# Pacing of the layer-0 gate/up weight loads on the sync queue

A Trainium2 kernel in raw Bass, reviewed for correctness before it was run.

## The reference

~~~python
import numpy as np
import jax
import jax.numpy as jnp
def _softmax(x, axis=-1):
    return jax.nn.softmax(x, axis=axis)
def _gelu(x):
    return jax.nn.gelu(x, approximate=True)
def _silu(x):
    return jax.nn.silu(x)
def _sigmoid(x):
    return jax.nn.sigmoid(x)
def _layernorm(x, axis=-1, eps=1e-05):
    m = jnp.mean(x, axis=axis, keepdims=True)
    v = jnp.var(x, axis=axis, keepdims=True)
    return (x - m) / jnp.sqrt(v + eps)
def _scatter_add(tgt, idx, src, axis=0):
    return tgt.at[idx].add(src)
def _segment_sum(src, seg, n):
    return jax.ops.segment_sum(src, seg, n)
kernel_name = 'mk_flamingo_gated_d2_seqx_r8_5a30d8'
def setup_inputs(seed: int=0):
    np.random.seed(seed)
    _w = jnp.asarray
    def _rec_inputs():
        import jax
        import jax.numpy as jnp
        _rk = jax.random.key(seed)
        x = 7.22e-05 + 1 * jax.random.normal(jax.random.fold_in(_rk, 1), (4, 256, 256), jnp.float32)
        _lenS = 256 - jax.random.randint(jax.random.fold_in(_rk, 7), (4,), 0, max(1, 256 // 4) + 1, jnp.int32)
        _lenS2 = 256 - jax.random.randint(jax.random.fold_in(_rk, 8), (4,), 0, max(1, 256 // 4) + 1, jnp.int32)
        _ctx_2048P = jax.random.normal(jax.random.fold_in(_rk, 11), (4, 16, 256), jnp.float32)
        _ctx_2048c = jax.random.dirichlet(jax.random.fold_in(_rk, 511), 0.3 * jnp.ones((16,), jnp.float32), (4, 256))
        _ctx_2048t = jnp.einsum('bsk,bkd->bsd', _ctx_2048c, _ctx_2048P)
        _ctx_2048t = _ctx_2048t * jax.lax.rsqrt(jnp.mean(jnp.square(_ctx_2048t)) + 1e-12) * 0.953939
        ctx_2048 = -0.000514642 + 1.00011 * (_ctx_2048t + 0.3 * jax.random.normal(jax.random.fold_in(_rk, 611), (4, 256, 256), jnp.float32))
        _g = jax.random.normal(jax.random.fold_in(_rk, 9001), (2, 2), jnp.float32)
        _g = jnp.sign(_g) * jnp.maximum(jnp.abs(_g), 1.0) + (_g == 0) * 1.0
        g_xattn = _g[0]
        g_ffn = _g[1]
        return (x, ctx_2048, g_xattn, g_ffn)
    x, ctx_2048, g_xattn, g_ffn = _rec_inputs()
    def _L0_xattn_setup():
        import jax, jax.numpy as jnp
        import numpy as np
        D_MODEL = 256
        NUM_HEADS = 16
        HEAD_DIM = D_MODEL // NUM_HEADS
        def _fq_sym(x, axis):
            s = jnp.max(jnp.abs(x), axis=axis, keepdims=True) / 127.0
            s = jnp.maximum(s, 1e-08)
            q = jnp.clip(jnp.round(x / s), -127.0, 127.0) * s
            return x + jax.lax.stop_gradient(q - x)
        def _fq_unsigned(x, axis):
            s = jnp.max(x, axis=axis, keepdims=True) / 255.0
            s = jnp.maximum(s, 1e-08)
            q = jnp.clip(jnp.round(x / s), 0.0, 255.0) * s
            return x + jax.lax.stop_gradient(q - x)
        key = jax.random.key(seed)
        ks = jax.random.split(key, 8)
        B, N, M, C = (2, 256, 64, D_MODEL)
        return {'x': jax.random.normal(ks[0], (B, N, C), jnp.float32), 'cond': jax.random.normal(ks[1], (B, M, C), jnp.float32), 'Wq': jax.random.normal(ks[2], (C, C), jnp.float32) * 0.02, 'bq': jnp.zeros((C,), jnp.float32), 'Wkv': jax.random.normal(ks[3], (C, 2 * C), jnp.float32) * 0.02, 'bkv': jnp.zeros((2 * C,), jnp.float32), 'Wp': jax.random.normal(ks[4], (C, C), jnp.float32) * 0.02, 'bp': jnp.zeros((C,), jnp.float32)}
    _L0_xattn_all = _L0_xattn_setup()
    _L0_xattn_in = {k: v for k, v in _L0_xattn_all.items() if k in ('Wq', 'bq', 'Wkv', 'bkv', 'Wp', 'bp')}
    del _L0_xattn_all
    def _L0_ffn_setup():
        import jax, jax.numpy as jnp
        import numpy as np
        E = 32
        D = 256
        I = 176
        NG = 8
        TKG = 4
        TOPK = 8
        SCALE = 2.5
        SI = I * 2
        def _route(x, router_weight, e_bias):
            T = x.shape[0]
            scores = jax.nn.sigmoid(x @ router_weight.T)
            sfc = scores + e_bias[None, :]
            grp = sfc.reshape(T, NG, E // NG)
            top2, _ = jax.lax.top_k(grp, 2)
            group_scores = top2.sum(-1)
            _, gidx = jax.lax.top_k(group_scores, TKG)
            gmask = jnp.zeros((T, NG), sfc.dtype).at[jnp.arange(T)[:, None], gidx].set(1.0)
            smask = jnp.repeat(gmask, E // NG, axis=1)
            masked = jnp.where(smask > 0, sfc, 0.0)
            _, topk_idx = jax.lax.top_k(masked, TOPK)
            topk_w = jnp.take_along_axis(scores, topk_idx, axis=1)
            topk_w = topk_w / (topk_w.sum(-1, keepdims=True) + 1e-20)
            topk_w = topk_w * SCALE
            combine = jnp.zeros((T, E), scores.dtype).at[jnp.arange(T)[:, None], topk_idx].add(topk_w)
            return combine
        key = jax.random.key(seed)
        ks = jax.random.split(key, 8)
        s = 0.02
        return {'hidden_states': jax.random.normal(ks[0], (2, 256, D), jnp.float32), 'router_weight': jax.random.normal(ks[1], (E, D), jnp.float32) * s, 'e_bias': jnp.zeros((E,), jnp.float32), 'Wg': jax.random.normal(ks[2], (E, I, D), jnp.float32) * s, 'Wu': jax.random.normal(ks[3], (E, I, D), jnp.float32) * s, 'Wd': jax.random.normal(ks[4], (E, D, I), jnp.float32) * s, 'sWg': jax.random.normal(ks[5], (SI, D), jnp.float32) * s, 'sWu': jax.random.normal(ks[6], (SI, D), jnp.float32) * s, 'sWd': jax.random.normal(ks[7], (D, SI), jnp.float32) * s}
    _L0_ffn_all = _L0_ffn_setup()
    _L0_ffn_in = {k: v for k, v in _L0_ffn_all.items() if k in ('router_weight', 'e_bias', 'Wg', 'Wu', 'Wd', 'sWg', 'sWu', 'sWd')}
    del _L0_ffn_all
    def _L1_xattn_setup():
        import jax, jax.numpy as jnp
        import numpy as np
        N_HEAD = 8
        key = jax.random.key(seed)
        k1, k2, k3 = jax.random.split(key, 3)
        b, d, m = (4, 128, 256)
        c, n = (128, 256)
        q = jax.random.normal(k1, (b, d, m), dtype=jnp.float32)
        k = jax.random.normal(k2, (d // d * b, d, n), dtype=jnp.float32).reshape(b, d, n)
        v = jax.random.normal(k3, (b, c, n), dtype=jnp.float32)
        return {'q': q, 'k': k, 'v': v}
    _L1_xattn_all = _L1_xattn_setup()
    _L1_xattn_in = {k: v for k, v in _L1_xattn_all.items() if k in ()}
    del _L1_xattn_all
    def _L1_ffn_setup():
        import jax, jax.numpy as jnp
        import numpy as np
        HID = 256
        N_EXP = 32
        F_EXP = 96
        TOP_K = 6
        F_SH = 192
        B, S = (1, 128)
        key = jax.random.key(seed)
        ks = jax.random.split(key, 8)
        s = 0.02
        return {'hidden_states': jax.random.normal(ks[0], (B, S, HID), dtype=jnp.float32), 'gate_w': jax.random.normal(ks[1], (HID, N_EXP), dtype=jnp.float32) * s, 'wg': jax.random.normal(ks[2], (N_EXP, HID, F_EXP), dtype=jnp.float32) * s, 'wu': jax.random.normal(ks[3], (N_EXP, HID, F_EXP), dtype=jnp.float32) * s, 'wd': jax.random.normal(ks[4], (N_EXP, F_EXP, HID), dtype=jnp.float32) * s, 'sg': jax.random.normal(ks[5], (HID, F_SH), dtype=jnp.float32) * s, 'su': jax.random.normal(ks[6], (HID, F_SH), dtype=jnp.float32) * s, 'sd': jax.random.normal(ks[7], (F_SH, HID), dtype=jnp.float32) * s}
    _L1_ffn_all = _L1_ffn_setup()
    _L1_ffn_in = {k: v for k, v in _L1_ffn_all.items() if k in ('gate_w', 'wg', 'wu', 'wd', 'sg', 'su', 'sd')}
    del _L1_ffn_all
    return {'x': x, 'ctx_2048': ctx_2048, 'g_xattn': g_xattn, 'g_ffn': g_ffn, 'L0_xattn_Wq': _L0_xattn_in['Wq'], 'L0_xattn_bq': _L0_xattn_in['bq'], 'L0_xattn_Wkv': _L0_xattn_in['Wkv'], 'L0_xattn_bkv': _L0_xattn_in['bkv'], 'L0_xattn_Wp': _L0_xattn_in['Wp'], 'L0_xattn_bp': _L0_xattn_in['bp'], 'L0_ffn_router_weight': _L0_ffn_in['router_weight'], 'L0_ffn_e_bias': _L0_ffn_in['e_bias'], 'L0_ffn_Wg': _L0_ffn_in['Wg'], 'L0_ffn_Wu': _L0_ffn_in['Wu'], 'L0_ffn_Wd': _L0_ffn_in['Wd'], 'L0_ffn_sWg': _L0_ffn_in['sWg'], 'L0_ffn_sWu': _L0_ffn_in['sWu'], 'L0_ffn_sWd': _L0_ffn_in['sWd'], 'L1_ffn_gate_w': _L1_ffn_in['gate_w'], 'L1_ffn_wg': _L1_ffn_in['wg'], 'L1_ffn_wu': _L1_ffn_in['wu'], 'L1_ffn_wd': _L1_ffn_in['wd'], 'L1_ffn_sg': _L1_ffn_in['sg'], 'L1_ffn_su': _L1_ffn_in['su'], 'L1_ffn_sd': _L1_ffn_in['sd']}
def reference(x, ctx_2048, g_xattn, g_ffn, L0_xattn_Wq, L0_xattn_bq, L0_xattn_Wkv, L0_xattn_bkv, L0_xattn_Wp, L0_xattn_bp, L0_ffn_router_weight, L0_ffn_e_bias, L0_ffn_Wg, L0_ffn_Wu, L0_ffn_Wd, L0_ffn_sWg, L0_ffn_sWu, L0_ffn_sWd, L1_ffn_gate_w, L1_ffn_wg, L1_ffn_wu, L1_ffn_wd, L1_ffn_sg, L1_ffn_su, L1_ffn_sd):
    import jax
    import jax.numpy as jnp
    def _L0_xattn_ref(x, cond, Wq, bq, Wkv, bkv, Wp, bp):
        import jax, jax.numpy as jnp
        import numpy as np
        D_MODEL = 256
        NUM_HEADS = 16
        HEAD_DIM = D_MODEL // NUM_HEADS
        def _fq_sym(x, axis):
            s = jnp.max(jnp.abs(x), axis=axis, keepdims=True) / 127.0
            s = jnp.maximum(s, 1e-08)
            q = jnp.clip(jnp.round(x / s), -127.0, 127.0) * s
            return x + jax.lax.stop_gradient(q - x)
        def _fq_unsigned(x, axis):
            s = jnp.max(x, axis=axis, keepdims=True) / 255.0
            s = jnp.maximum(s, 1e-08)
            q = jnp.clip(jnp.round(x / s), 0.0, 255.0) * s
            return x + jax.lax.stop_gradient(q - x)
        B, N, C = x.shape
        H, hd = (NUM_HEADS, HEAD_DIM)
        q = (x @ Wq + bq).reshape(1, B * N, H, hd)
        kv = (cond @ Wkv + bkv).reshape(1, -1, 2, H, hd)
        k, v = (kv[:, :, 0], kv[:, :, 1])
        scale = 1.0 / np.sqrt(hd).astype(np.float32)
        q = jnp.transpose(q * scale, (0, 2, 1, 3))
        k = jnp.transpose(k, (0, 2, 1, 3))
        v = jnp.transpose(v, (0, 2, 1, 3))
        q = _fq_sym(q, axis=-1)
        k = _fq_sym(k, axis=-1)
        v = _fq_sym(v, axis=2)
        attn = jnp.einsum('bhqd,bhkd->bhqk', q, k)
        attn = jax.nn.softmax(attn.astype(jnp.float32), axis=-1)
        attn = _fq_unsigned(attn, axis=-1)
        out = jnp.einsum('bhqk,bhkd->bhqd', attn, v)
        out = jnp.transpose(out, (0, 2, 1, 3)).reshape(B, N, C)
        return out @ Wp + bp
    def _L0_ffn_ref(hidden_states, router_weight, e_bias, Wg, Wu, Wd, sWg, sWu, sWd):
        import jax, jax.numpy as jnp
        import numpy as np
        E = 32
        D = 256
        I = 176
        NG = 8
        TKG = 4
        TOPK = 8
        SCALE = 2.5
        SI = I * 2
        def _route(x, router_weight, e_bias):
            T = x.shape[0]
            scores = jax.nn.sigmoid(x @ router_weight.T)
            sfc = scores + e_bias[None, :]
            grp = sfc.reshape(T, NG, E // NG)
            top2, _ = jax.lax.top_k(grp, 2)
            group_scores = top2.sum(-1)
            _, gidx = jax.lax.top_k(group_scores, TKG)
            gmask = jnp.zeros((T, NG), sfc.dtype).at[jnp.arange(T)[:, None], gidx].set(1.0)
            smask = jnp.repeat(gmask, E // NG, axis=1)
            masked = jnp.where(smask > 0, sfc, 0.0)
            _, topk_idx = jax.lax.top_k(masked, TOPK)
            topk_w = jnp.take_along_axis(scores, topk_idx, axis=1)
            topk_w = topk_w / (topk_w.sum(-1, keepdims=True) + 1e-20)
            topk_w = topk_w * SCALE
            combine = jnp.zeros((T, E), scores.dtype).at[jnp.arange(T)[:, None], topk_idx].add(topk_w)
            return combine
        orig = hidden_states.shape
        x = hidden_states.reshape(-1, orig[-1])
        combine = _route(x, router_weight, e_bias)
        def body(acc, ws):
            wg, wu, wd, cw = ws
            h = jax.nn.silu(x @ wg.T) * (x @ wu.T)
            return (acc + cw[:, None] * (h @ wd.T), None)
        acc, _ = jax.lax.scan(body, jnp.zeros_like(x), (Wg, Wu, Wd, combine.T))
        shared = jax.nn.silu(x @ sWg.T) * (x @ sWu.T) @ sWd.T
        return (acc + shared).reshape(orig)
    def _L1_xattn_ref(q, k, v):
        import jax, jax.numpy as jnp
        import numpy as np
        N_HEAD = 8
        b, d, m = q.shape
        c = v.shape[1]
        h = N_HEAD
        qh = q.reshape(b * h, d // h, m)
        kh = k.reshape(b * h, d // h, -1)
        vh = v.reshape(b * h, c // h, -1)
        scale = 1.0 / jnp.sqrt(jnp.asarray(d // h, dtype=q.dtype))
        qk = jnp.einsum('bdm,bdn->bmn', qh, kh) * scale
        sm = jax.nn.softmax(qk, axis=-1)
        ret = jnp.einsum('bmn,bcn->bcm', sm, vh)
        return ret.reshape(b, c, m)
    def _L1_ffn_ref(hidden_states, gate_w, wg, wu, wd, sg, su, sd):
        import jax, jax.numpy as jnp
        import numpy as np
        HID = 256
        N_EXP = 32
        F_EXP = 96
        TOP_K = 6
        F_SH = 192
        B, S = (1, 128)
        orig_shape = hidden_states.shape
        x = hidden_states.reshape(-1, HID)
        scores = jax.nn.sigmoid(x @ gate_w)
        topk_w, topk_i = jax.lax.top_k(scores, TOP_K)
        topk_w = topk_w / (jnp.sum(topk_w, axis=-1, keepdims=True) + 1e-20)
        combine = jnp.sum(jax.nn.one_hot(topk_i, N_EXP, dtype=topk_w.dtype) * topk_w[..., None], axis=1)
        g = jnp.einsum('td,edf->tef', x, wg)
        u = jnp.einsum('td,edf->tef', x, wu)
        act = jax.nn.silu(g) * u
        routed = jnp.einsum('tef,efd,te->td', act, wd, combine)
        routed = routed.reshape(orig_shape)
        shared = jax.nn.silu(hidden_states @ sg) * (hidden_states @ su) @ sd
        return routed + shared
    x = x + jnp.tanh(g_xattn[0]) * _L0_xattn_ref(_layernorm(x, axis=-1), ctx_2048, L0_xattn_Wq, L0_xattn_bq, L0_xattn_Wkv, L0_xattn_bkv, L0_xattn_Wp, L0_xattn_bp)
    x = x + jnp.tanh(g_ffn[0]) * _L0_ffn_ref(_layernorm(x, axis=-1), L0_ffn_router_weight, L0_ffn_e_bias, L0_ffn_Wg, L0_ffn_Wu, L0_ffn_Wd, L0_ffn_sWg, L0_ffn_sWu, L0_ffn_sWd)
    x = x + jnp.tanh(g_xattn[1]) * _L1_xattn_ref(_layernorm(x, axis=-1), ctx_2048, ctx_2048)
    x = x + jnp.tanh(g_ffn[1]) * _L1_ffn_ref(_layernorm(x, axis=-1), L1_ffn_gate_w, L1_ffn_wg, L1_ffn_wu, L1_ffn_wd, L1_ffn_sg, L1_ffn_su, L1_ffn_sd)
    return x
_drawn_inputs = setup_inputs
def setup_inputs(seed=0):
    import zlib
    import numpy as np
    out = dict(_drawn_inputs(seed))
    spreads = {'g_ffn': (-1.0, 0.6),
     'L0_xattn_bq': (0.0, 0.8),
     'L0_xattn_bkv': (0.0, 0.492),
     'L0_xattn_bp': (0.0, 0.1),
     'L0_ffn_e_bias': (0.0, 0.8)}
    factors = {'L0_xattn_Wq': 8.0,
     'L0_xattn_Wkv': 4.787,
     'L0_xattn_Wp': 2.947,
     'L0_ffn_router_weight': 8.0,
     'L0_ffn_Wg': 6.052,
     'L0_ffn_Wu': 5.98,
     'L0_ffn_Wd': 5.976,
     'L0_ffn_sWg': 3.82,
     'L0_ffn_sWu': 3.779,
     'L0_ffn_sWd': 3.784,
     'L1_ffn_gate_w': 8.0,
     'L1_ffn_wg': 8.0,
     'L1_ffn_wu': 8.0,
     'L1_ffn_wd': 8.0,
     'L1_ffn_sg': 4.225,
     'L1_ffn_su': 4.144,
     'L1_ffn_sd': 4.159}
    for name, (base, spread) in spreads.items():
        noise = np.random.default_rng([zlib.crc32(name.encode()), seed]).standard_normal(out[name].shape)
        drawn = base * np.exp(spread * noise) if base else spread * noise
        out[name] = jnp.asarray(drawn.astype(out[name].dtype))
    for name, factor in factors.items():
        out[name] = (out[name] * factor).astype(out[name].dtype)
    return out
~~~

## The kernel before

This version passed the check below.

Parts that the change does not touch are left out, as marked.

~~~python
from contextlib import ExitStack
import concourse.bass as bass
from concourse import mybir
F32 = mybir.dt.float32
F16 = mybir.dt.float16
BF16 = mybir.dt.bfloat16
I32 = mybir.dt.int32
U32 = mybir.dt.uint32
ALU = mybir.AluOpType
ACT = mybir.ActivationFunctionType
AX = mybir.AxisListType
P = 128
T = 1024
NT = T // P
D = 256
KD = D // P
BANK = 512
NH = T // BANK
HEADS0, HD0 = 16, 16
Q_PARTS = (0, 0, 0, 1, 1, 1, 2, 2)
K_PARTS = (0, 1, 2, 0, 1, 2, 0, 1)
PAIRS = len(Q_PARTS)
assert PAIRS * HD0 == P and set(zip(Q_PARTS, K_PARTS)) == {(i, j) for i in range(3) for j in range(3)} - {(2, 2)}
K_SLOTS = 5
ROUND = 1.5 * 2.0 ** 23
LIFT = 1024.0
P_RING, PT_RING, LAG = 4, 4, 4
S_RING = 3
TH = NT // 2
HT = T // 2
QMAX, PMAX = 127.0, 255.0
SMIN = 1e-8
BATCH, SEQ = 4, 256
HEADS1, HD1 = 8, 32
SCALE1 = HD1 ** -0.5
PER_TILE = P // HD1
PAIRS1 = NT * PER_TILE // 2
A1_RING = 4
EXPERTS = 32
ROWS = P // EXPERTS
GROUPS, GTOP = 8, 4
TOP = (8, 6)
BLOCKS = tuple((T * k + EXPERTS * (P - 1)) // P for k in TOP)
ROW = D + 2 * EXPERTS
SEG = T
BIG = 3.0e38
EPS = 1e-5
# ... lines 48 to 55 left out
def build(nc, a):
    ctx = ExitStack()
    with ctx:
        def sb(name, shape, dt=F32, stack=ctx):
            return stack.enter_context(nc.sbuf_tensor(name, shape, dt))
        def sem(name):
            return ctx.enter_context(nc.semaphore(name))
        psum = ctx.enter_context(nc.psum_tensor("psum", [P, 8, BANK], F32))
# ... lines 64 to 142 left out
        xs_dram = [nc.dram_tensor(f"xs_dram{i}", (EXPERTS * SEG, ROW), F32, kind="Internal").ap() for i in range(2)]
        y_dram = [nc.dram_tensor(f"y_dram{i}", (T * TOP[i] + Y_RING * P, D), F32, kind="Internal").ap() for i in range(2)]
# ... lines 145 to 176 left out
        W = sb("W", [P, 44 * 2 * D])
# ... lines 178 to 222 left out
        STACKS = HEADS0 + 2
        STACK_ON_ACT = [i not in (8, 9, 10, 13, 14, 16) for i in range(STACKS)]
# ... lines 225 to 444 left out
                            last = pe.matmul(bank(2 + u % 2), wkv_raw[:, k, cols], ctxT[:, k, n * BANK:(n + 1) * BANK],
                                             start=k == 0, stop=k == KD - 1)
                        last.then_inc(c1["v_ps"], 1)
                pe.wait_ge(c1["ident"], 2)
                for n in range(NH):
                    pe.wait_ge(c1["xn"], NT // NH * (n + 1))
                    for k in range(KD):
                        u = n * KD + k
                        for j in range(BANK // P):
                            last = pe.transpose(bank(4 + u)[:, j * P:(j + 1) * P],
                                                xn[:, n * (BANK // P) + j, k * P:(k + 1) * P], ident[:, :])
                        last.then_inc(c1["x_ps"], 1)
                def stack(i):
                    if i >= 4:
                        pe.wait_ge(*stack_copied(i - 4))
                    into = bank16(4 + i % 4, BF16)
                    if i < HEADS0:
                        flat = k_rows.rearrange("p (t h) r d -> p t h (r d)", h=HEADS0)
                        for t in range(NT):
                            at_ = slice(t * P, (t + 1) * P)
                            for side in range(2):
                                last = pe.transpose(into[side * P // 2:(side + 1) * P // 2, at_],
                                                    flat[:, t, i, side * HD0:side * HD0 + P // 2], identb[:, :])
                    else:
                        last = q_tile_turned(pe, into, 0, i - HEADS0)
                    last.then_inc(c1["st_ps"], 1)
                pe.wait_ge(ld["wq"], 16)
                pe.wait_ge(c1["k_sb"], NT // 2)
                pe.wait_ge(c1["v_sb"], KD * NH)
                project_tokens(xT, wq_raw, c1["q_ps"], NT // 2, c1["q_sb"], c1["x_sb"])
                pe.wait_ge(c1["rows"], 1)
                pe.wait_ge(c1["low"], 1)
                for i in range(8):
                    stack(i)
                pe.wait_ge(c1["vi"], 1)
                pe.wait_ge(c1["q_sb"], NT // 2)
                for c in range(KD):
                    for t in range(NT):
                        last = pe.transpose(bank16(2 + c, BF16)[:, t * P:(t + 1) * P],
                                            viT[:, c, t * P:(t + 1) * P], identb[:, :])
                    last.then_inc(c1["vt_ps"], 1)
                for i in range(8, HEADS0):
                    stack(i)
                pe.wait_ge(c1["v16"], KD)
                pe.wait_ge(c1["rows"], 2)
                for i in range(HEADS0, STACKS):
                    stack(i)
        UNITS, TILES = (176, 96), (44, 24)
        PART_ROWS, PARTS = (88, 96), (2, 1)
        SHARED = (3, 2)
        SUMMED_ON_PE = (1, 4, 7)
        GATE_SCALE = (2.5, 1.0)
        STEPS = HEADS0 * NT
        TURN_AT = (2, 6, 10, 14, 18, 22, 26, 30, 34, 36, 62, 64, 66, 68)
        wffn = (a["wffn0"], a["wffn1"])
        units = []
        for layer in range(2):
            for t in range(NT):
                units += [(layer, "shared", t, part) for part in range(SHARED[layer])]
            units += [(layer, "routed", b, 0) for b in range(BLOCKS[layer])]
        FIRST = (0, NT * SHARED[0] + BLOCKS[0])
        LAST = (FIRST[1], len(units))
        def routed(q):
            return units[q][1] == "routed"
        def block_no(q):
            layer, _, b, _ = units[q]
            return layer * BLOCKS[0] + b
        def unit_of_block(n):
            layer = n >= BLOCKS[0]
            return FIRST[layer] + NT * SHARED[layer] + n - layer * BLOCKS[0]
        def ends(q):
            layer, kind, _, part = units[q]
            return kind == "routed" or part == SHARED[layer] - 1
        def item(q):
            return sum(1 for i in range(q) if ends(i))
        def unit_shape(q):
            layer, kind, _, _ = units[q]
            if kind == "shared":
                return P, P, 1
            return UNITS[layer], PART_ROWS[layer], PARTS[layer]
        items = [q for q in range(len(units)) if ends(q)]
        def y_read(i):
            q = items[i]
            if routed(q):
                return cf["y_sb"], sum(1 for j in items[:i + 1] if routed(j))
            return cf["x_sh"], sum(1 for j in items[:i + 1] if not routed(j))
        UNIT = [slice(2 * u, 2 * u + 2) for u in range(NT // 2)]
        def step_at(s):
            return s // HEADS0, s % HEADS0
        def s_bank(s):
            return 2 + 2 * (s % S_RING)
        def post_bank(layer, u):
            return 7 if (layer, u) == (0, 3) else 1
        def turn_no(layer, u):
            return NT // 2 * layer + u + 1
        def ring_turn(layer, b, size):
            return b // size + 1 + (len(range(b % size, BLOCKS[0], size)) if layer else 0)
        def done_before(layer, b, size):
            return layer * BLOCKS[0] + max(0, b - size + 1)
        def scatters(layer, u):
            return [(k, t) for k in range(TOP[layer]) for t in (2 * u, 2 * u + 1)]
        c2 = {n: sem("c2_" + n) for n in ("max", "scores", "exp", "p16", "out_ps", "rden", "osb", "q_ps", "q")}
        pT_in = [sem(f"c2_pT_in{i}") for i in range(PT_RING)]
        cn = [{n: sem(f"cn{i}_" + n) for n in ("stats", "rstd", "xn")} for i in range(3)]
        chain = {n: sem("chain_" + n) for n in ("dve", "pool")}
        cp = {n: sem("cp_" + n) for n in (
            "bp", "o_ps", "o_sb", "y_ps", "x", "x_ps", "x_sb", "route_ps", "route_sb", "mask", "rank_ps", "ranked", "placed",
            "rep", "rep_ps", "tab")}
        scattered = [sem(f"scattered{i}") for i in range(2)]
        cw = {n: sem("cw_" + n) for n in ("shared", "gu0", "gu1", "down1")}
        xs_in = [sem(f"xs_in{i}") for i in range(XS_RING)]
        dn_in = [sem(f"dn_in{i}") for i in range(XS_RING)]
        y_out = [sem(f"y_out{i}") for i in range(Y_RING)]
        y_in = [sem(f"y_in{i}") for i in range(NT)]
        cf = {n: sem("cf_" + n) for n in (
            "xT_ps", "xT_sb", "g_ps", "s", "h", "hT_ps", "hT_sb", "down", "y_ps", "y_sb", "x_sh", "idx", "half", "pe_sum", "sum")}
        cx = {n: sem("cx_" + n) for n in (
            "scores", "bias", "exp", "rs", "pT_ps", "pT_a", "pT_d", "out_ps", "inv", "out", "x")}
        stored = sem("stored")
        def pT_landed(s):
            return pT_in[s % PT_RING], 16 * (s // PT_RING + 1)
        def y2_landed(layer, t):
            return y_in[t], 16 * (layer + 1)
        def rows_of(layer, t):
            return y2_last[t] if layer else y2[t % Y2_RING]
        def all_scattered(layer, slot):
            return 16 * (len(range(slot, BLOCKS[0], Y_RING)) + layer * len(range(slot, BLOCKS[1], Y_RING)))
        def pair_cols(u):
            return slice(2 * u * P, (2 * u + 2) * P)
        def tile_cols(t):
            return slice(t * P, (t + 1) * P)
        with nc.Block() as block:
            @block.sync
            def _(sp):
                def turn(s):
                    sp.wait_ge(c2["p16"], s + 1)
                    if s >= PT_RING:
                        sp.wait_ge(c2["out_ps"], s - PT_RING + 1)
                    sp.dma_start_transpose(pT[:, s % PT_RING, :, :], p16[:, s % P_RING, :]).then_inc(pT_in[s % PT_RING], 16)
                def tiles_in(layer, first, n, done):
                    src = wffn[layer][SHARED[layer] + first:SHARED[layer] + first + n, :, 0:2 * D]
                    at = slice(first * 2 * D, (first + n) * 2 * D)
                    sp.dma_start(W[:, at].rearrange("p (j n) -> p j n", j=n), src.rearrange("j p n -> p j n")).then_inc(done, 16)
                def shared_in(layer):
                    n = SHARED[layer]
                    sp.dma_start(sw[:, 0:n, :], wffn[layer][0:n].rearrange("j p n -> p j n")).then_inc(cw["shared"], 16)
                def table_of(layer, b):
                    n = min(IDX, BLOCKS[layer] - b)
                    _, rows = nc.values_load_multi_w_load_instructions(
                        tab[0:1, 0, b:b + n], engines=(mybir.EngineType.SP,), min_val=0, max_val=EXPERTS * SEG - P)
                    if layer == 1:
                        return [(r, None) for r in rows]
                    _, experts = nc.values_load_multi_w_load_instructions(
                        tab[0:1, 1, b:b + n], engines=(mybir.EngineType.SP,), min_val=0, max_val=EXPERTS - 1)
                    return list(zip(rows, experts))
                def block_in(layer, b, row, expert):
                    slot = b % XS_RING
                    if ring_turn(layer, b, XS_RING) > 1:
                        sp.wait_ge(cf["xT_ps"], done_before(layer, b, XS_RING))
                        sp.wait_ge(cf["idx"], done_before(layer, b, XS_RING))
                    sp.dma_start(xs[:, slot, :], xs_dram[layer][bass.DynSlice(row, P), :]).then_inc(xs_in[slot], 16)
                    if layer == 0:
                        if b >= XS_RING:
                            sp.wait_ge(cf["down"], unit_of_block(b - XS_RING) + 1)
                        rows = wffn[0][SHARED[0]:, :, 2 * D:].rearrange("j (e c s) n -> j e c s n", e=EXPERTS, s=2)
                        for half in range(2):
                            sp.dma_start(dn[slot][half * TILES[0]:(half + 1) * TILES[0], :, :],
                                         rows[:, bass.DynSlice(expert, 1), :, half, :].rearrange("j e c n -> j (e c) n")
                                         ).then_inc(dn_in[slot], 16)
                def blocks_in(layer):
                    sp.wait_ge(cp["tab"], layer + 1)
                    table = table_of(layer, 0)
                    sp.wait_ge(scattered[layer], 16 * NT * TOP[layer])
                    for b in range(BLOCKS[layer]):
                        if b and b % IDX == 0:
                            table = table_of(layer, b)
                        block_in(layer, b, *table[b % IDX])
                def sums_in(layer, t):
                    k = TOP[layer]
                    if layer == 0 and t >= Y2_RING:
                        sp.wait_ge(cf["sum"], t - Y2_RING + 1)
                    src = y_dram[layer][t * P * k:(t + 1) * P * k, :].rearrange("(p k) d -> p (k d)", k=k)
                    sp.dma_start(rows_of(layer, t)[:, 0:k * D], src).then_inc(y_in[t], 16)
                def layer_out(layer):
                    for slot in range(Y_RING):
                        sp.wait_ge(y_out[slot], all_scattered(layer, slot))
                loaded = 0
                for s in range(STEPS):
                    turn(s)
                    if s == TURN_AT[-1] + 8:
                        sp.wait_ge(c2["q_ps"], len(TURN_AT))
                        shared_in(0)
                    if s in (70, 86):
                        sp.wait_ge(c2["scores"], STEPS // 2)
                        tiles_in(0, 16 + (s - 70) // 4, 4, cw["gu0"])
                        loaded += 1
                sp.wait_ge(c2["scores"], STEPS)
                for first in (0, 4, 8, 12, 24, 28, 32, 36, 40):
                    if first == 32:
                        sp.wait_ge(c2["out_ps"], STEPS)
                    sp.wait_ge(cw["gu0"], 16 * loaded)
                    tiles_in(0, first, 4, cw["gu0"])
                    loaded += 1
                sp.wait_ge(cp["y_ps"], NT // 2)
                blocks_in(0)
                layer_out(0)
                for t in range(NT):
                    sums_in(0, t)
                shared_in(1)
                for first in range(0, TILES[1], 4):
                    tiles_in(1, first, 4, cw["gu1"])
                sp.wait_ge(cx["pT_ps"], 2 * PAIRS1)
                sp.wait_ge(cf["sum"], NT)
                down1 = wffn[1][SHARED[1]:, :, 2 * D:].rearrange("j (e r) n -> j r e n", r=ROWS)
                for r in range(ROWS):
                    sp.dma_start(dn1[r * TILES[1]:(r + 1) * TILES[1], :, :], down1[:, r, :, :]).then_inc(cw["down1"], 16)
                blocks_in(1)
                layer_out(1)
                o = a["out"].rearrange("(n p) d -> p n d", p=P)
                for t in range(NT):
                    sums_in(1, t)
                for u in range(NT // 2):
                    sp.wait_ge(cf["sum"], NT + 2 * u + 2)
                    sp.dma_start(o[:, UNIT[u], :], x[:, UNIT[u], :]).then_inc(stored, 16)
                sp.wait_ge(stored, 16 * (NT // 2))
            @block.tensor
            def _(pe):
                def scores(s):
                    t, head = step_at(s)
                    if t and head % 8 == 0:
                        pe.wait_ge(c2["q"], 2 * t - 1 + head // 8)
                    if s >= S_RING:
                        pe.wait_ge(c2["exp"], s - S_RING + 1)
                    for n in range(NH):
                        last = pe.matmul(bank(s_bank(s) + n), qstack[:, t // TH, head, t % TH * P:(t % TH + 1) * P],
                                         kstack[:, head, n * BANK:(n + 1) * BANK], start=True, stop=True)
                    last.then_inc(c2["scores"], 1)
                def attend(s):
                    t, head = step_at(s)
                    if head == 0 and t >= 1:
                        pe.wait_ge(c2["osb"], t)
                    pe.wait_ge(*pT_landed(s))
                    out = bank(0)[:, head * HD0:(head + 1) * HD0]
                    for k in range(NT):
                        v = v16[:, k, head * HD0:(head + 1) * HD0]
                        pe.matmul(out, pT[:, s % PT_RING, k, :], v, start=k == 0, stop=False)
                        last = pe.matmul(out, unlift[:, :], v, start=False, stop=k == NT - 1)
                    last.then_inc(c2["out_ps"], 1)
                def q_transposed(j):
                    pe.wait_ge(c2["q"], j)
                    if TURN_AT[j] > 4 * HEADS0 - 4:
                        pe.wait_ge(cp["ranked"], 1)
                    q_tile_turned(pe, bank16(1, BF16), 1 + j // 2, j % 2).then_inc(c2["q_ps"], 1)
                def o_transposed(u):
                    pe.wait_ge(c2["osb"], 2 * u + 2)
                    if u < 2:
                        pe.wait_ge(c2["q"], (10, 14)[u])
                    if u == NT // 2 - 1:
                        pe.wait_ge(c2["exp"], STEPS)
                    elif u > 0:
                        pe.wait_ge(cp["ranked"], u)
                    ps = bank(post_bank(0, u))
                    for k in range(KD):
                        for i in range(2):
                            last = pe.transpose(ps[:, k * D + i * P:k * D + (i + 1) * P],
                                                osb[:, (2 * u + i) % TH, k * P:(k + 1) * P], ident[:, :])
                    last.then_inc(cp["o_ps"], 1)
                def project(u):
                    pe.wait_ge(cp["o_sb"], u + 1)
                    ps = bank(post_bank(0, u))
                    for i in range(2):
                        for k in range(KD):
                            last = pe.matmul(ps[:, i * D:(i + 1) * D], oT[:, k, tile_cols(2 * u + i)], wp[:, k, :],
                                             start=k == 0, stop=k == KD - 1)
                    last.then_inc(cp["y_ps"], 1)
                def x_transposed(layer, u):
                    pe.wait_ge(cn[2 * layer]["xn"], 2 * u + 2)
                    if layer == 1:
                        pe.wait_ge(cp["ranked"], turn_no(1, u) - 1)
                    ps = bank(post_bank(layer, u))
                    for k in range(KD):
                        for i in range(2):
                            last = pe.transpose(ps[:, k * D + i * P:k * D + (i + 1) * P], xn[:, 2 * u + i, k * P:(k + 1) * P],
                                                ident[:, :])
                    last.then_inc(cp["x_ps"], 1)
                def route(layer, u):
                    pe.wait_ge(cp["x_sb"], turn_no(layer, u))
                    ps = bank(post_bank(layer, u))
                    for i in range(2):
                        for k in range(KD):
                            last = pe.matmul(ps[:, i * EXPERTS:(i + 1) * EXPERTS], xT[:, k, tile_cols(2 * u + i)],
                                             rw[:, layer, k, :], start=k == 0, stop=k == KD - 1)
                    last.then_inc(cp["route_ps"], 1)
                def rank(layer, u):
                    pe.wait_ge(cp["mask"], turn_no(layer, u))
                    first, second = mask[:, 2 * u, :], mask[:, 2 * u + 1, :]
                    one, two, total = [bank(post_bank(layer, u))[:, i * EXPERTS:(i + 1) * EXPERTS] for i in range(3)]
                    pe.matmul(one, before[:, :], first, start=True, stop=True)
                    pe.matmul(two, before[:, :], second, start=True, stop=False)
                    pe.matmul(two, ones[:, :], first, start=False, stop=True)
                    pe.matmul(total, ones[:, :], first, start=True, stop=False)
                    pe.matmul(total, ones[:, :], second, start=False, stop=True).then_inc(cp["rank_ps"], 1)
                def spread(layer):
                    pe.wait_ge(cp["rep"], layer + 1)
                    if layer == 1:
                        pe.wait_ge(cx["pT_a"], PAIRS1)
                    nb = BLOCKS[layer]
                    for i in range(4):
                        last = pe.matmul(bank(7)[:, i * P:i * P + nb], rep[:, i, :], ident[:, 0:nb], start=True, stop=True)
                    last.then_inc(cp["rep_ps"], 1)
                def x_block_transposed(q):
                    layer, _, b, _ = units[q]
                    n = block_no(q)
                    slot = b % XS_RING
                    pe.wait_ge(xs_in[slot], 16 * ring_turn(layer, b, XS_RING))
                    if b == 0:
                        pe.wait_ge(cp["tab"], layer + 1)
                    if n >= 2:
                        pe.wait_ge(cf["xT_sb"], n - 1)
                    ps = bank((7, 0)[n % 2])
                    for k in range(KD):
                        last = pe.transpose(ps[:, k * P:(k + 1) * P], xs[:, slot, k * P:(k + 1) * P], ident[:, :])
                    last.then_inc(cf["xT_ps"], 1)
                def expert_in(q):
                    layer, _, b, _ = units[q]
                    if b == 0:
                        pe.wait_ge(cp["tab"], layer + 1)
                    _, of_block[q] = nc.values_load_multi_w_load_instructions(
                        tab[0:1, 1, b:b + 1], engines=(mybir.EngineType.PE,), min_val=0, max_val=EXPERTS - 1)
                def gate_up(q):
                    layer, kind, index, part = units[q]
                    if q >= 2:
                        pe.wait_ge(cf["h"], q - 1)
                    n_units, _, _ = unit_shape(q)
                    out = bank(2 + q % 2)[:, 0:2 * n_units]
                    if kind == "shared":
                        pe.wait_ge(cw["shared"], 16 * (layer + 1))
                        pe.wait_ge(cp["x_sb"], turn_no(layer, index // 2))
                        for k in range(KD):
                            last = pe.matmul(out, xT[:, k, tile_cols(index)], sw[:, part, k * D:(k + 1) * D],
                                             start=k == 0, stop=k == KD - 1)
                    else:
                        n = block_no(q)
                        if index == 0 and layer == 0:
                            pe.wait_ge(cw["gu0"], 16 * 11)
                        elif index == 0:
                            pe.wait_ge(cw["gu1"], 16 * 6)
                            pe.wait_ge(cw["down1"], 16 * ROWS)
                        pe.wait_ge(cf["xT_sb"], n + 1)
                        for k in range(KD):
                            last = pe.matmul(out, xTs[:, n % 2, k, :],
                                             Wv[layer][:, k, :, :, bass.DynSlice(of_block[q][0], 1), :],
                                             start=k == 0, stop=k == KD - 1)
                    last.then_inc(cf["g_ps"], 1)
                def h_transposed(q):
                    pe.wait_ge(cf["h"], q + 1)
                    if q > 0:
                        pe.wait_ge(cf["hT_sb"], q)
                    _, rows, parts = unit_shape(q)
                    for c in range(parts):
                        last = pe.transpose(bank(4)[0:rows, c * P:(c + 1) * P], h[:, q % 2, c * rows:(c + 1) * rows], ident[:, :])
                    last.then_inc(cf["hT_ps"], 1)
                def down(q):
                    layer, kind, index, part = units[q]
                    i = item(q)
                    pe.wait_ge(cf["hT_sb"], q + 1)
                    if i >= 2 and part == 0:
                        pe.wait_ge(*y_read(i - 2))
                    _, rows, parts = unit_shape(q)
                    out = bank(5 + i % 2)[:, 0:D]
                    if kind == "routed" and layer == 0:
                        pe.wait_ge(dn_in[index % XS_RING], 32 * (index // XS_RING + 1))
                    for c in range(parts):
                        if kind == "shared":
                            w = sw[:, part, 2 * D:]
                        elif layer == 0:
                            w = dn[index % XS_RING][:, c, :]
                        else:
                            w = dn1[:, bass.DynSlice(of_block[q][0], 1), :].rearrange("p e n -> p (e n)")
                        last = pe.matmul(out, hT[0:rows, q % 2, c * P:(c + 1) * P], w, start=part == 0 and c == 0,
                                         stop=ends(q) and c == parts - 1)
                    last.then_inc(cf["down"], 1)
                def ffn(layer, i):
                    first, end = FIRST[layer], LAST[layer]
                    q = first + i
                    if q + 1 < end and routed(q + 1):
                        x_block_transposed(q + 1)
                    if q < end:
                        gate_up(q)
                    if q + 1 < end and routed(q + 1):
                        expert_in(q + 1)
                    if first <= q - 1 < end:
                        h_transposed(q - 1)
                    if first <= q - 2 < end:
                        down(q - 2)
                def scores1(n):
                    t = n // 2
                    pe.wait_ge(ld["ctok"], 16)
                    pe.wait_ge(cn[1]["xn"], t + 1)
                    if n >= 2:
                        pe.wait_ge(cx["exp"], n - 1)
# ... lines 846 to 1513 left out
def kernel(**inputs):
# ... lines 1515 to 1519 left out
    dram = {k[3:]: nc.dram_tensor(k, v.shape, mybir.dt.from_np(v.dtype), kind="ExternalInput").ap()
            for k, v in arrays.items()}
    dram["out"] = nc.dram_tensor("out", (T, D), F32, kind="ExternalOutput").ap()
# ... lines 1523 to 1526 left out
~~~

## The change

The sync engine streams the first expert layer's gate and up weights into `W` in eleven loads of four tiles each, two during the attention steps and nine after the last scores. The change relaxes the pacing between the nine later loads. Each load now waits for one load fewer than have been issued, so a load can be queued while its predecessor is still landing and the fixed DMA cost overlaps. The tensor engine still waits for all eleven loads before its first routed gate/up matmul.

~~~diff
--- before.py
+++ after.py
@@ -641,9 +641,9 @@
                 sp.wait_ge(c2["scores"], STEPS)
                 for first in (0, 4, 8, 12, 24, 28, 32, 36, 40):
                     if first == 32:
                         sp.wait_ge(c2["out_ps"], STEPS)
-                    sp.wait_ge(cw["gu0"], 16 * loaded)
+                    sp.wait_ge(cw["gu0"], 16 * (loaded - 1))
                     tiles_in(0, first, 4, cw["gu0"])
                     loaded += 1
                 sp.wait_ge(cp["y_ps"], NT // 2)
                 blocks_in(0)
~~~

## The check

The check is the build for the chip, then a run in the instruction-level simulator with its race detector on. The run must end, and the outputs must be finite and agree with the reference within bounds. The ways it can end:

A. it passes
B. a data race: two accesses to the same memory (SBUF, PSUM or DRAM) that nothing orders, a PSUM bank conflict among them
C. a semaphore race: a wait that different increments can meet, or an increment or clear that is not ordered with a wait and can change what the wait sees
D. deadlock or hang: instructions wait on each other for ever, whether the build finds the cycle, the simulator stops, or the run times out
E. NaN or inf turns up in an output or on the way
F. wrong values: finite, but they differ from the reference by more than the check allows
G. a read of memory that was never written or still holds another tile's data, or an access out of bounds
H. the build refuses the kernel: no space, an operand or instruction that the hardware rules do not allow, or a check of the builder such as low-precision accumulation
I. the chip stops the program with an error

## The review, before the run

**Counts on `cw["gu0"]`.** Only `tiles_in(0, ...)` increments it, by 16 per DMA. Loads are issued at s = 70 and s = 86, then for the nine values of `first`, which makes eleven. The consumer waits with `pe.wait_ge(cw["gu0"], 16 * 11)`, the exact total. That wait is unambiguous, and nothing increments the semaphore afterwards. Every threshold in the loop is reachable: `loaded` runs from 2 to 10, so the waits are 16, 32, ..., 144, each below what has already been issued. No deadlock follows.

**Coverage and overlap of `W`.** Tiles 16–23 are loaded early, then 0–15, then 24–43, for 44 in all. The column ranges `first * 2 * D` to `(first + n) * 2 * D` are disjoint, so loads in flight together do not write the same bytes.

**Reuse of memory under `W`.** The guards `c2["scores"]` at `STEPS // 2` and at `STEPS`, and `c2["out_ps"]` at `STEPS` before tile 32, are unchanged. They protect against earlier readers. The pacing wait on `gu0` only observes the weight loads themselves, so relaxing it removes no edge towards the attention buffers.

**Values.** No arithmetic, layout or dtype changes. The matmuls on `Wv[0]` still start after all eleven loads, so the data they read is complete. NaN, stale reads and wrong numbers have no route through this edit.

**What the relaxed wait means.** This place deserves the least trust. At `first == 0`, `loaded` is 2 and the new line is `sp.wait_ge(cw["gu0"], 16 * (loaded - 1))`, a wait for 16.

Two DMAs have been issued by then: the one at s = 70 and the one at s = 86. No wait on `gu0` stands between them. The sync engine's waits in between are on `p16`, `out_ps`, at s = 76 `q_ps`, and at s = 86 again `scores`.

Where two loads on one semaphore are in flight together, a count below their total can come from the first load, from the second, or from a mixture. The Trainium skill's page "DMA: Bandwidth & Descriptors" says that up to 16 engines each post their own increment, that completion is not FIFO per issuing engine, and that two DMAs in flight on one semaphore make an intermediate threshold ambiguous. Sharing the sync queue does not repair this.

The later thresholds also lie below the amount issued. At `first == 4` the wait is 32 with three loads issued (48 possible). At `first == 8` it is 48 with four issued (64 possible), and at the last trip 144 with ten issued (160 possible). In the old code every wait asked for the full amount issued so far, so each had one meaning, including the first one at 32 after two unpaced loads.

**Does it matter that no data hangs on this wait?** For results, no; the loop wait only paces issue. The check runs a race detector, though, and a wait that different unordered increments can satisfy is a fault of the semaphore protocol whatever it guards.

The rest of the shown kernel avoids this form. `pT_in`, `xs_in`, `dn_in` and `y_in` have one semaphore per slot or tile. `dn_in` has two halves but is waited at `32 * (...)`, the total. `gu1`, `down1`, `scattered` and `stored` are waited at their totals. Nothing in the shown code waits on a partial sum of concurrent DMAs, so the earlier pass does not show that the detector tolerates one.

**The way it could pass.** The detector might treat DMAs of one queue as completing in order, or judge only by the simulated times, at which the s = 70 load has probably landed long before the wait. The ring-of-semaphores style argues against the first.

**Checked and safe.** PSUM banks are untouched. `blocks_in(0)` is still gated by `cp["y_ps"]`, `cp["tab"]` and `scattered[0]`. `shared_in(0)` uses its own semaphore.

Chances: A 14%, B 3%, C 79%, D 1%, E 0.5%, F 0.5%, G 1%, H 0.5%, I 0.5%.

Forecast: C

## The result

The version failed with a semaphore race.

~~~text
SemaphoreRace: SP (I-1106) waits for semaphore $183 cw_gu0 >= 48, which can be met by SP (I-1102) (incremented it to 48) and also by SP (I-1104) (incremented it to 64): on hardware the wait may pass after either.
~~~

## The repair

A later version passed the same check. Against the failing version:

~~~diff
--- before.py
+++ after.py
@@ -545,19 +545,20 @@
             return [(k, t) for k in range(TOP[layer]) for t in (2 * u, 2 * u + 1)]
         c2 = {n: sem("c2_" + n) for n in ("max", "scores", "exp", "p16", "out_ps", "rden", "osb", "q_ps", "q")}
         pT_in = [sem(f"c2_pT_in{i}") for i in range(PT_RING)]
         cn = [{n: sem(f"cn{i}_" + n) for n in ("stats", "rstd", "xn")} for i in range(3)]
         chain = {n: sem("chain_" + n) for n in ("dve", "pool")}
         cp = {n: sem("cp_" + n) for n in (
             "bp", "o_ps", "o_sb", "y_ps", "x", "x_ps", "x_sb", "route_ps", "route_sb", "mask", "rank_ps", "ranked", "placed",
             "rep", "rep_ps", "tab")}
         scattered = [sem(f"scattered{i}") for i in range(2)]
-        cw = {n: sem("cw_" + n) for n in ("shared", "gu0", "gu1", "down1")}
+        cw = {n: sem("cw_" + n) for n in ("shared", "gu1", "down1")}
+        gu0 = [sem(f"cw_gu0_{i}") for i in range(2)]
         xs_in = [sem(f"xs_in{i}") for i in range(XS_RING)]
         dn_in = [sem(f"dn_in{i}") for i in range(XS_RING)]
         y_out = [sem(f"y_out{i}") for i in range(Y_RING)]
         y_in = [sem(f"y_in{i}") for i in range(NT)]
         cf = {n: sem("cf_" + n) for n in (
             "xT_ps", "xT_sb", "g_ps", "s", "h", "hT_ps", "hT_sb", "down", "y_ps", "y_sb", "x_sh", "idx", "half", "pe_sum", "sum")}
         cx = {n: sem("cx_" + n) for n in (
             "scores", "bias", "exp", "rs", "pT_ps", "pT_a", "pT_d", "out_ps", "inv", "out", "x")}
         stored = sem("stored")
@@ -630,26 +631,26 @@
                         sp.wait_ge(y_out[slot], all_scattered(layer, slot))
                 loaded = 0
                 for s in range(STEPS):
                     turn(s)
                     if s == TURN_AT[-1] + 8:
                         sp.wait_ge(c2["q_ps"], len(TURN_AT))
                         shared_in(0)
                     if s in (70, 86):
                         sp.wait_ge(c2["scores"], STEPS // 2)
-                        tiles_in(0, 16 + (s - 70) // 4, 4, cw["gu0"])
+                        tiles_in(0, 16 + (s - 70) // 4, 4, gu0[loaded % 2])
                         loaded += 1
                 sp.wait_ge(c2["scores"], STEPS)
                 for first in (0, 4, 8, 12, 24, 28, 32, 36, 40):
                     if first == 32:
                         sp.wait_ge(c2["out_ps"], STEPS)
-                    sp.wait_ge(cw["gu0"], 16 * (loaded - 1))
-                    tiles_in(0, first, 4, cw["gu0"])
+                    sp.wait_ge(gu0[loaded % 2], 16 * (loaded // 2))
+                    tiles_in(0, first, 4, gu0[loaded % 2])
                     loaded += 1
                 sp.wait_ge(cp["y_ps"], NT // 2)
                 blocks_in(0)
                 layer_out(0)
                 for t in range(NT):
                     sums_in(0, t)
                 shared_in(1)
                 for first in range(0, TILES[1], 4):
                     tiles_in(1, first, 4, cw["gu1"])
@@ -780,19 +781,20 @@
                     if kind == "shared":
                         pe.wait_ge(cw["shared"], 16 * (layer + 1))
                         pe.wait_ge(cp["x_sb"], turn_no(layer, index // 2))
                         for k in range(KD):
                             last = pe.matmul(out, xT[:, k, tile_cols(index)], sw[:, part, k * D:(k + 1) * D],
                                              start=k == 0, stop=k == KD - 1)
                     else:
                         n = block_no(q)
                         if index == 0 and layer == 0:
-                            pe.wait_ge(cw["gu0"], 16 * 11)
+                            pe.wait_ge(gu0[0], 16 * 6)
+                            pe.wait_ge(gu0[1], 16 * 5)
                         elif index == 0:
                             pe.wait_ge(cw["gu1"], 16 * 6)
                             pe.wait_ge(cw["down1"], 16 * ROWS)
                         pe.wait_ge(cf["xT_sb"], n + 1)
                         for k in range(KD):
                             last = pe.matmul(out, xTs[:, n % 2, k, :],
                                              Wv[layer][:, k, :, :, bass.DynSlice(of_block[q][0], 1), :],
                                              start=k == 0, stop=k == KD - 1)
                     last.then_inc(cf["g_ps"], 1)
~~~

## Why

**The line.** The fault is the new pacing wait in the loop over `first`:

`sp.wait_ge(cw["gu0"], 16 * (loaded - 1))`

All eleven weight loads increment the one semaphore `cw["gu0"]` by 16 each. The line lets a load stay in flight while the next is issued, so the threshold lies below the sum of what has been issued.

**The arithmetic of the message.** Two loads are issued at s = 70 and s = 86, so `loaded` is 2 when the loop starts.

| trip | `loaded` | wait | issued so far |
|---|---|---|---|
| `first == 0` | 2 | 16 | 32 |
| `first == 4` | 3 | 32 | 48 |
| `first == 8` | 4 | 48 | 64 |

The tool reports a wait for `cw_gu0 >= 48`. Only `loaded == 4` gives 48, so the reported wait is the one of `first == 8`.

Four loads have been issued by then. The third increment takes the count to 48 and the fourth takes it to 64. These are the two meetings in the text: "(incremented it to 48)" and "(incremented it to 64)". If increments follow issue order, they belong to the loads of `first == 0` and `first == 4`.

Before the load of `first == 4` was issued, sync had waited on `cw["gu0"]` for no more than 32. That does not require the load of `first == 0` to have landed. Both may be in flight at once, and nothing orders their increments.

In the version before, the same trip waited for 64 with 64 issued. Only the completion of every load issued by then could meet that.

**The repair.** `gu0` becomes two semaphores, and load number `loaded` increments `gu0[loaded % 2]`. Its wait is `sp.wait_ge(gu0[loaded % 2], 16 * (loaded // 2))`.

Counting from 0, exactly `loaded // 2` earlier loads have the same parity. Each wait therefore asks for everything issued so far on that semaphore. Each semaphore has at most one load in flight, so each threshold has one meaning.

The depth the change aimed at is kept. Before load n is issued, load n − 2 has landed by this wait and load n − 3 by the wait before it, from the point where the loop reaches such loads. Load n − 1 may still be in flight.

The tensor engine's `16 * 11` becomes `16 * 6` on `gu0[0]` and `16 * 5` on `gu0[1]`. Loads 0, 2, ..., 10 are six and loads 1, 3, ..., 9 are five, so all eleven are still required.

This is a cure and does not merely silence the check, because the ambiguity itself is gone. Every line of the repair belongs to it: removing `"gu0"` from `cw`, adding the list, and retargeting the early loads, the loop and the consumer.

**Not settled.** By the same count, the waits for 16 and 32 also lie below what had been issued. The tool names 48 and not these. The early loads may have landed long before in simulated time, or the detector may treat them differently; the message does not say.

Restoring `16 * loaded` would also remove the fault, as the version before shows, at the price of the overlap between those loads.

## On a chip

In the lines shown, probably no wrong result: the wait only paces loads into disjoint columns of `W`, and the tensor engine still waits for all eleven, so on a chip a load might merely be issued earlier than meant. The ambiguity itself is real there, since the Trainium skill's page "DMA: Bandwidth & Descriptors" says that two DMAs in flight on one semaphore can pass a partial count early and reports stale data from it where a reader relied on the count. That no reader relies on this one rests on the code shown, and no chip run is shown.

## The review in hindsight

The review was right in letter and cause. The deciding step was to compare each threshold with the amount issued, instead of stopping at the consumer's exact total. It also wrote down the trip the tool later named: "At `first == 8` it is 48 with four issued (64 possible)".

It then refused to let the harmless purpose of the wait settle the matter: a pacing wait that different increments can meet is still a fault of the protocol.

One point stays open. The review's first example was `first == 0`, waiting for 16 over the loads of s = 70 and s = 86. By the count that wait too lies below what had been issued, yet the tool's message does not name it. If the detector goes by simulated times, the review's own remark that the s = 70 load had probably landed long before points to the later trips, where loads follow one another closely, as the likelier ones to be reported.

## What to carry to other kernels

When a change lets one more DMA stay in flight, compare every wait on its semaphore with the total issued before that wait. Where the DMAs concerned may be in flight together, a threshold below that total can be met by more than one completion, even when all of them leave from one queue. One way to keep n loads in flight, used by the repair with n = 2, is to rotate n semaphores, let each wait ask for everything issued on its own semaphore, and split the consumer's total between them; waits that guard the reuse of memory are a separate matter. Here the check rejected an ambiguous wait although, in the lines shown, it only paces issue and guards no data.
